# Retuning the per-slot tensor-engine budget that spreads projection and feed-forward matmuls over the scan's 32 slots

A Trainium2 kernel in raw Bass, reviewed for correctness before it was run.

## The reference

~~~python
import numpy as np
import jax
import jax.numpy as jnp
def _softmax(x, axis=-1):
    return jax.nn.softmax(x, axis=axis)
def _gelu(x):
    return jax.nn.gelu(x, approximate=True)
def _silu(x):
    return jax.nn.silu(x)
def _sigmoid(x):
    return jax.nn.sigmoid(x)
def _layernorm(x, axis=-1, eps=1e-05):
    m = jnp.mean(x, axis=axis, keepdims=True)
    v = jnp.var(x, axis=axis, keepdims=True)
    return (x - m) / jnp.sqrt(v + eps)
def _scatter_add(tgt, idx, src, axis=0):
    return tgt.at[idx].add(src)
def _segment_sum(src, seg, n):
    return jax.ops.segment_sum(src, seg, n)
kernel_name = 'mk_lm_tower_d1_tok_ids2048_r4_3226a8'
def setup_inputs(seed: int=0):
    np.random.seed(seed)
    _w = jnp.asarray
    def _rec_inputs():
        import jax
        import jax.numpy as jnp
        _rk = jax.random.key(seed)
        x = jax.random.randint(jax.random.fold_in(_rk, 1), (2, 2048), 0, 168, jnp.int32)
        return x
    x = _rec_inputs()
    def _L0_tok_setup():
        import jax, jax.numpy as jnp
        import numpy as np
        NUM_SLOTS = 168
        NUM_CATS = 512
        BATCH, SEQ = (128, 200)
        key = jax.random.key(seed)
        k1, k2 = jax.random.split(key)
        inputs_hour = jax.random.randint(k1, (BATCH, SEQ), 0, NUM_SLOTS)
        catid_time_matrix = jax.random.normal(k2, (NUM_SLOTS, NUM_CATS), dtype=jnp.float32)
        return {'inputs_hour': inputs_hour, 'catid_time_matrix': catid_time_matrix}
    _L0_tok_all = _L0_tok_setup()
    _L0_tok_in = {k: v for k, v in _L0_tok_all.items() if k in ('catid_time_matrix',)}
    del _L0_tok_all
    def _L0_attn_setup():
        import jax, jax.numpy as jnp
        import numpy as np
        D_MODEL = 512
        STATE = 16
        KCONV = 4
        EXPAND = 2
        D_INNER = D_MODEL * EXPAND
        EPS = 1e-05
        def _silu(v):
            return v * jax.nn.sigmoid(v)
        key = jax.random.key(seed)
        ks = jax.random.split(key, 10)
        s = 0.02
        x = jax.random.normal(ks[0], (2, 512, D_MODEL), dtype=jnp.float32)
        norm_w = jnp.ones((D_MODEL,), jnp.float32)
        in_proj_w = jax.random.normal(ks[1], (D_INNER * 2, D_MODEL), jnp.float32) * s
        conv_w = jax.random.normal(ks[2], (D_INNER, 1, KCONV), jnp.float32) * s
        conv_b = jnp.zeros((D_INNER,), jnp.float32)
        x_proj_w = jax.random.normal(ks[3], (STATE * 2 + 1, D_INNER), jnp.float32) * s
        dt_w = jax.random.normal(ks[4], (D_INNER, 1), jnp.float32) * s
        dt_b = jnp.zeros((D_INNER,), jnp.float32)
        A_log = jnp.log(jnp.broadcast_to(jnp.arange(1, STATE + 1, dtype=jnp.float32)[None, :], (D_INNER, STATE)))
        D_param = jnp.ones((D_INNER,), jnp.float32)
        out_proj_w = jax.random.normal(ks[5], (D_MODEL, D_INNER), jnp.float32) * s
        return {'x': x, 'norm_w': norm_w, 'in_proj_w': in_proj_w, 'conv_w': conv_w, 'conv_b': conv_b, 'x_proj_w': x_proj_w, 'dt_w': dt_w, 'dt_b': dt_b, 'A_log': A_log, 'D_param': D_param, 'out_proj_w': out_proj_w}
    _L0_attn_all = _L0_attn_setup()
    _L0_attn_in = {k: v for k, v in _L0_attn_all.items() if k in ('norm_w', 'in_proj_w', 'conv_w', 'conv_b', 'x_proj_w', 'dt_w', 'dt_b', 'A_log', 'D_param', 'out_proj_w')}
    del _L0_attn_all
    def _L0_ffn_setup():
        import jax, jax.numpy as jnp
        import numpy as np
        HIDDEN = 512
        INTER = 1376
        LUT_SIZE = 16
        def _ghost_linear(x, idx, lut):
            w = lut[idx]
            return jnp.einsum('bsh,oh->bso', x, w)
        key = jax.random.key(seed)
        k_x, k_lut, k_g, k_u, k_d = jax.random.split(key, 5)
        x = jax.random.normal(k_x, (2, 1024, HIDDEN), dtype=jnp.float32)
        lut = jax.random.normal(k_lut, (LUT_SIZE,), dtype=jnp.float32) * 0.02
        gate_idx = jax.random.randint(k_g, (INTER, HIDDEN), 0, LUT_SIZE, dtype=jnp.int32)
        up_idx = jax.random.randint(k_u, (INTER, HIDDEN), 0, LUT_SIZE, dtype=jnp.int32)
        down_idx = jax.random.randint(k_d, (HIDDEN, INTER), 0, LUT_SIZE, dtype=jnp.int32)
        return {'x': x, 'lut': lut, 'gate_idx': gate_idx, 'up_idx': up_idx, 'down_idx': down_idx}
    _L0_ffn_all = _L0_ffn_setup()
    _L0_ffn_in = {k: v for k, v in _L0_ffn_all.items() if k in ('lut', 'gate_idx', 'up_idx', 'down_idx')}
    del _L0_ffn_all
    return {'x': x, 'L0_tok_catid_time_matrix': _L0_tok_in['catid_time_matrix'], 'L0_attn_norm_w': _L0_attn_in['norm_w'], 'L0_attn_in_proj_w': _L0_attn_in['in_proj_w'], 'L0_attn_conv_w': _L0_attn_in['conv_w'], 'L0_attn_conv_b': _L0_attn_in['conv_b'], 'L0_attn_x_proj_w': _L0_attn_in['x_proj_w'], 'L0_attn_dt_w': _L0_attn_in['dt_w'], 'L0_attn_dt_b': _L0_attn_in['dt_b'], 'L0_attn_A_log': _L0_attn_in['A_log'], 'L0_attn_D_param': _L0_attn_in['D_param'], 'L0_attn_out_proj_w': _L0_attn_in['out_proj_w'], 'L0_ffn_lut': _L0_ffn_in['lut'], 'L0_ffn_gate_idx': _L0_ffn_in['gate_idx'], 'L0_ffn_up_idx': _L0_ffn_in['up_idx'], 'L0_ffn_down_idx': _L0_ffn_in['down_idx']}
def reference(x, L0_tok_catid_time_matrix, L0_attn_norm_w, L0_attn_in_proj_w, L0_attn_conv_w, L0_attn_conv_b, L0_attn_x_proj_w, L0_attn_dt_w, L0_attn_dt_b, L0_attn_A_log, L0_attn_D_param, L0_attn_out_proj_w, L0_ffn_lut, L0_ffn_gate_idx, L0_ffn_up_idx, L0_ffn_down_idx):
    import jax
    import jax.numpy as jnp
    def _L0_tok_ref(inputs_hour, catid_time_matrix):
        import jax, jax.numpy as jnp
        import numpy as np
        NUM_SLOTS = 168
        NUM_CATS = 512
        BATCH, SEQ = (128, 200)
        probs = jax.nn.softmax(catid_time_matrix, axis=1)
        return probs[inputs_hour]
    def _L0_attn_ref(x, norm_w, in_proj_w, conv_w, conv_b, x_proj_w, dt_w, dt_b, A_log, D_param, out_proj_w):
        import jax, jax.numpy as jnp
        import numpy as np
        D_MODEL = 512
        STATE = 16
        KCONV = 4
        EXPAND = 2
        D_INNER = D_MODEL * EXPAND
        EPS = 1e-05
        def _silu(v):
            return v * jax.nn.sigmoid(v)
        residual = x
        xn = x * jax.lax.rsqrt(jnp.mean(x * x, axis=-1, keepdims=True) + EPS) * norm_w
        xz = jnp.einsum('bld,ed->ble', xn, in_proj_w)
        x_inner, z = jnp.split(xz, 2, axis=-1)
        xc = jnp.transpose(x_inner, (0, 2, 1))
        xc = jax.lax.conv_general_dilated(xc, conv_w, window_strides=(1,), padding=[(KCONV - 1, 0)], dimension_numbers=('NCH', 'OIH', 'NCH'), feature_group_count=D_INNER)
        xc = xc + conv_b[None, :, None]
        xc = _silu(jnp.transpose(xc, (0, 2, 1)))
        x_ssm = jnp.einsum('bld,ed->ble', xc, x_proj_w)
        dt = jax.nn.softplus(x_ssm[..., -1:] * dt_w[:, 0] + dt_b)
        B_p = x_ssm[..., :STATE]
        C_p = x_ssm[..., STATE:2 * STATE]
        A = -jnp.exp(A_log)
        batch = x.shape[0]
        h0 = jnp.zeros((batch, D_INNER, STATE), x.dtype)
        def step(h, inp):
            dt_t, B_t, C_t, u_t = inp
            dA = jnp.exp(dt_t[..., None] * A)
            h = dA * h + (dt_t * u_t)[..., None] * B_t[:, None, :]
            y_t = jnp.sum(h * C_t[:, None, :], axis=-1) + D_param * u_t
            return (h, y_t)
        seq_first = lambda a: jnp.swapaxes(a, 0, 1)
        _, ys = jax.lax.scan(step, h0, (seq_first(dt), seq_first(B_p), seq_first(C_p), seq_first(xc)))
        y = jnp.swapaxes(ys, 0, 1)
        y = y * _silu(z)
        return jnp.einsum('ble,de->bld', y, out_proj_w) + residual
    def _L0_ffn_ref(x, lut, gate_idx, up_idx, down_idx):
        import jax, jax.numpy as jnp
        import numpy as np
        HIDDEN = 512
        INTER = 1376
        LUT_SIZE = 16
        def _ghost_linear(x, idx, lut):
            w = lut[idx]
            return jnp.einsum('bsh,oh->bso', x, w)
        gate = _ghost_linear(x, gate_idx, lut)
        up = _ghost_linear(x, up_idx, lut)
        h = jax.nn.silu(gate) * up
        return _ghost_linear(h, down_idx, lut)
    h = _L0_tok_ref(x, L0_tok_catid_time_matrix)
    h = h + _L0_attn_ref(_layernorm(h, axis=-1), L0_attn_norm_w, L0_attn_in_proj_w, L0_attn_conv_w, L0_attn_conv_b, L0_attn_x_proj_w, L0_attn_dt_w, L0_attn_dt_b, L0_attn_A_log, L0_attn_D_param, L0_attn_out_proj_w)
    h = h + _L0_ffn_ref(_layernorm(h, axis=-1), L0_ffn_lut, L0_ffn_gate_idx, L0_ffn_up_idx, L0_ffn_down_idx)
    return h
_drawn_inputs = setup_inputs
def setup_inputs(seed=0):
    import zlib
    import numpy as np
    out = dict(_drawn_inputs(seed))
    spreads = {'L0_attn_norm_w': (1.0, 0.6),
     'L0_attn_conv_b': (0.0, 0.578),
     'L0_attn_dt_b': (0.0, 0.8),
     'L0_attn_D_param': (1.0, 0.6)}
    factors = {'L0_attn_in_proj_w': 4.103,
     'L0_attn_conv_w': 8.0,
     'L0_attn_x_proj_w': 8.0,
     'L0_attn_dt_w': 8.0,
     'L0_attn_A_log': 8.0,
     'L0_attn_out_proj_w': 4.009,
     'L0_ffn_lut': 8.0}
    for name, (base, spread) in spreads.items():
        noise = np.random.default_rng([zlib.crc32(name.encode()), seed]).standard_normal(out[name].shape)
        drawn = base * np.exp(spread * noise) if base else spread * noise
        out[name] = jnp.asarray(drawn.astype(out[name].dtype))
    for name, factor in factors.items():
        out[name] = (out[name] * factor).astype(out[name].dtype)
    return out
~~~

## The kernel before

This version passed the check below.

Parts that the change does not touch are left out, as marked.

~~~python
from contextlib import ExitStack
import concourse.bass as bass
from concourse import mybir
F32 = mybir.dt.float32
BF16 = mybir.dt.bfloat16
I32 = mybir.dt.int32
ALU = mybir.AluOpType
ACT = mybir.ActivationFunctionType
AX_X = mybir.AxisListType.X
P = 128
V = 168
V1 = V - P
DM = 512
DK = DM // P
DI = 1024
ET = DI // P
NS = 16
TOK = 4096
SEQ = 2048
LUTN = 16
FF = 1376
OT = (FF + P - 1) // P
WTILES = 3 * OT
EPS = 1e-5
TA = 512
HALO = 3
NA = TOK // TA
WPC = (WTILES - 1) // NA
TB = 256
NB = TOK // TB
CPB = SEQ // TB
TBB = TB // P
QN = 4
GQ = NS // QN
QUADS = ET * GQ
PAIRS = ET // 2
QP = 2 * GQ
NG = 3
ND = 3
SHARE = 2.95
FIRST_FREE = [-3, -1, -2]
GU0 = 15
NF = 3
LAG = 2
CB, CZ, CX = 0, DM, DM + DI
CT = DM + 2 * DI
def quad(q):
    return 2 * (q // QP) + q % 2, (q % QP) // 2
def last_user(q, n):
    return q - n if q >= n else max(u for u in range(QUADS) if u % n == q % n) - QUADS
def plan():
    pe, act, dve, pool = ({s: [] for s in range(QUADS)} for _ in range(4))
    for p in range(-1, PAIRS - 1):
        s = QP * p + QP
        act[s + 1] += [("yT", p)]
        act[s + QP - 2] += [("du", p + 1)]
        pe[s + QP - 2] += [("du", p + 1)]
        s = (1, 13, 21, 28)[p + 1]
        pe[s] += [("yb", p)]
        dve[s + 2] += [("fin", p)]
    for p, s in enumerate([11, 18, 23, 26]):
        pe[s] += [("sz", p)]
        act[s + 2] += [("szc", p)]
    for tb, s in enumerate([10, 12]):
        pe[s] += [("xt", tb)]
    pieces = [("op", 0, n) for n in range(6)] + [("gu", -1, n) for n in range(4)]
    pieces += [("op", 0, n) for n in (6, 7)] + [("op", 1, n) for n in range(8)]
    pieces += [("dn", tb, n) for tb in range(TBB) for n in range(OT)]
    pieces += [("gu", o, n) for o in range(OT - 1) for n in range(4)]
    small = {"sz": 1.0, "du": 0.5, "yb": 0.5, "xt": 0.5}
    last, room = {}, 0.0
    for s in range(QUADS):
        room += SHARE - sum(small[t[0]] for t in pe[s])
        while pieces and room > 0 and (pieces[0][:2] != ("gu", 0) or s >= GU0):
            t = pieces.pop(0)
            pe[s] += [t]
            last[t[:2]] = s
            room -= 1
        room = min(room, 0.5)
    assert not pieces
    for tb in range(TBB):
        s = last["op", tb]
        act[s + 2] += [("h2", tb)]
        dve[s + 3] += [("stats", tb)]
        pool[s + 5] += [("rstd", tb)]
        dve[s + 5] += [("norm", tb)]
        act[(10, 12)[tb] + 2] += [("xnT", tb)]
        s = last["dn", tb]
        dve[s + 2] += [("out", tb)]
        act[s + 4] += [("store", tb)]
        act[s + 10] += [("keep", tb)]
    dve[last["op", 1] + 1] += [("onehot",)]
    for o in range(-1, OT - 1):
        s = last["gu", o]
        if s + 2 < QUADS:
            act[s + 2] += [("tanh", o)]
        else:
            act[1].insert(0, ("tanh", o - OT))
        if s + 3 < QUADS:
            pool[s + 3] += [("mid", o)]
        else:
            pool[3].insert(0, ("mid", o - OT))
    return pe, act, dve, pool
PE_PLAN, ACT_PLAN, DVE_PLAN, POOL_PLAN = plan()
PARTS = {"op": ET, "dn": OT, "gu": 4}
def wanted(t, scan, ffn):
    if t[0] in ("yb", "yT", "fin"):
        return scan or (ffn and t[1] < 0)
    if t[0] in ("onehot", "du", "sz", "szc"):
        return scan
    if t[0] in ("dn", "out", "store") or t[0] in ("gu", "tanh", "mid") and t[1] < 0:
        return True
    return ffn
def bank_uses(scan, ffn):
    seq = []
    for s in range(QUADS):
        for t in PE_PLAN[s]:
            if t[0] != "du" and wanted(t, scan, ffn) and t[:2] not in seq:
                seq.append(t[:2])
    return seq
def beside(e):
    return range(LUTN // ET * e, LUTN // ET * (e + 1))
def slot(plan, step):
    return [s for s in range(QUADS) if step in plan[s]][0]
def released(use):
    name, n = use
    step, plan = {"op": ("h2", ACT_PLAN), "xt": ("xnT", ACT_PLAN), "gu": ("tanh", ACT_PLAN), "dn": ("out", DVE_PLAN),
                  "yb": ("fin", DVE_PLAN), "sz": ("szc", ACT_PLAN)}[name]
    if name == "gu" and (step, n - OT) in sum(plan.values(), []):
        return QUADS + slot(plan, (step, n - OT))
    return slot(plan, (step, n))
class Banks:
    KINDS = {"loop": (True, True), "ffn": (False, True), "down": (False, False)}
    def __init__(self, turn):
        self.turn = turn
        self.seq, self.banks = self.assign(turn)
        self.turn_before = {"loop": "loop", "ffn": "loop", "down": "ffn"}[turn]
        self.before = self.assign(self.turn_before)
        self.done, self.done_before = self.finished(self.seq), self.finished(self.before[0])
    @staticmethod
    def finished(seq):
        return [t[:2] for s in range(QUADS) for t in PE_PLAN[s]
                if t[:2] in seq and (t[0] not in PARTS or t[2] == PARTS[t[0]] - 1)]
    def assign(self, turn):
        seq, banks, free = bank_uses(*self.KINDS[turn]), [], FIRST_FREE[:]
        for use in seq:
            b = free.index(min(free))
            banks.append(b)
            free[b] = released(use)
        return seq, banks
    def bank(self, use):
        if use not in self.seq:
            return self.before[1][self.before[0].index((use[0], use[1] + OT))]
        return self.banks[self.seq.index(use)]
    def filled(self, k, use):
        full = len(bank_uses(True, True))
        if use not in self.seq:
            return full * k + self.done_before.index((use[0], use[1] + OT)) + 1
        n = self.done.index(use) + 1
        if self.turn == "down":
            return full * k + len(self.before[0]) + n
        return full * k + (full + n)
    def previous(self, use):
        n = self.seq.index(use)
        b = self.banks[n]
        for m in range(n - 1, -1, -1):
            if self.banks[m] == b:
                return self.seq[m], 0
        seq, banks = self.before
        return [u for u, c in zip(seq, banks) if c == b][-1], 1
def lm_tower_kernel(nc, ids_a, ids_b, table, norm_w, in_wT, conv_w, conv_b, xp_wT, dt_w, dt_b, a_log,
                    d_par, out_wT, lut, widx, out):
    chan = nc.dram_tensor("chan", [P, ET, 2, TOK + TB], F32, kind="Internal").ap()
    bc = nc.dram_tensor("bc", [2 * NS, TOK], F32, kind="Internal").ap()
    with ExitStack() as ctx:
        def sb(name, shape, dt):
            return ctx.enter_context(nc.sbuf_tensor(name, shape, dt))
        def sem(name):
            return ctx.enter_context(nc.semaphore(name))
        ffw = sb("ffw", [P, WTILES, DM], F32)
        outw = sb("outw", [P, ET, DM], F32)
        part = sb("part", [P, 3, CX], BF16)
        pack = sb("pack", [P, CX], BF16)
        a_neg = sb("a_neg", [P, ET * NS], F32)
        dpar = sb("dpar", [P, ET], F32)
        ident = sb("ident", [P, P], F32)
        rows = sb("rows", [P, 2], F32)
        eps_e = sb("eps_e", [P, 1], F32)
        state = sb("state", [P, ET * NS], F32)
        work = sb("work", [P, 28720], F32)
        psum = ctx.enter_context(nc.psum_tensor("psum", [P, 8, 512], F32))
        class Region:
            def __init__(self, at=0):
                self.at = at
            def cut(self, shape, dt=F32):
                n = 1
                for d in shape:
                    n *= d
                words = (n * (2 if dt == BF16 else 4) + 3) // 4
                assert self.at + words <= 28720, self.at + words
                v = work[:, self.at:self.at + words]
                self.at += words
                if dt != F32:
                    v = v.bitcast(dt)
                    v = v[:, 0:n]
                if len(shape) == 2:
                    v = v.rearrange("p (a b) -> p a b", b=shape[1])
                elif len(shape) == 3:
                    v = v.rearrange("p (a b c) -> p a b c", b=shape[1], c=shape[2])
                return v
        ra = Region()
        u_sb = ra.cut([ET, TA])
        soft = ra.cut([ET, TA])
        relu = ra.cut([ET, TA])
        ra.at = 16384
        xpart = ra.cut([3, DI], BF16)
        xpack = ra.cut([DI], BF16)
        xpw = ra.cut([ET, 2 * NS + 1])
        pick = ra.cut([P])
        idsa = ra.cut([TA + HALO], I32)
        stage_a_buffers = ra.at
        oha = ra.cut([2, TA + HALO + 1], BF16)
        acc = [ra.cut([TA]) for _ in range(2)]
        pre = [ra.cut([TA]) for _ in range(2)]
        bcs = ra.cut([TA])
        widx_sb = [ra.cut([DM], I32) for _ in range(2)]
        prod = [ra.cut([DM]) for _ in range(4)]
        ra.at = max(ra.at, stage_a_buffers + 2 * DM + DK * V + 2 * DM + 3 * CT // 2 + 32)
        lut_sb = ra.cut([LUTN])
        cw = ra.cut([ET, 4])
        cb = ra.cut([ET])
        dtw = ra.cut([ET])
        dtb = ra.cut([ET])
        nw = ra.cut([DK])
        row_i = ra.cut([2], I32)
        rt = Region()
        inw = rt.cut([DK, 2 * DI])
        full = rt.cut([2, CT])
        rest = rt.cut([CT])
        rs2 = Region(stage_a_buffers)
# ... lines 241 to 341 left out
        VT = ((0, P), (1, V1))
# ... lines 343 to 1025 left out
def kernel(x, L0_tok_catid_time_matrix, L0_attn_norm_w, L0_attn_in_proj_w, L0_attn_conv_w, L0_attn_conv_b,
# ... lines 1027 to 1062 left out
    args = [nc.dram_tensor(n, a.shape, mybir.dt.from_np(a.dtype), kind="ExternalInput").ap()
            for n, a in arrays.items()]
    out = nc.dram_tensor("out", (TOK + LAG * TB, DM), F32, kind="ExternalOutput").ap()
# ... lines 1066 to 1069 left out
~~~

## The change

`plan()` deals 82 matmul pieces (output projection, gate/up, down) into the 32 slots of a scan trip and derives the ScalarE, VectorE and Pool follow-up steps from the slot where each group ends. `SHARE` is the piece budget that a slot receives, less the small PE jobs already placed there. Lowering it slightly spreads the gate/up matmuls more evenly towards the end of the trip, leaving TensorE more slack beside the scan. The bank rotation and completion counts are recomputed from the plan.

~~~diff
--- before.py
+++ after.py
@@ -36,9 +36,9 @@
 PAIRS = ET // 2
 QP = 2 * GQ
 NG = 3
 ND = 3
-SHARE = 2.95
+SHARE = 2.91
 FIRST_FREE = [-3, -1, -2]
 GU0 = 15
 NF = 3
 LAG = 2
~~~

## The check

The check is the build for the chip, then a run in the instruction-level simulator with its race detector on. The run must end, and the outputs must be finite and agree with the reference within bounds. The ways it can end:

A. it passes
B. a data race: two accesses to the same memory (SBUF, PSUM or DRAM) that nothing orders, a PSUM bank conflict among them
C. a semaphore race: a wait that different increments can meet, or an increment or clear that is not ordered with a wait and can change what the wait sees
D. deadlock or hang: instructions wait on each other for ever, whether the build finds the cycle, the simulator stops, or the run times out
E. NaN or inf turns up in an output or on the way
F. wrong values: finite, but they differ from the reference by more than the check allows
G. a read of memory that was never written or still holds another tile's data, or an access out of bounds
H. the build refuses the kernel: no space, an operand or instruction that the hardware rules do not allow, or a check of the builder such as low-precision accumulation
I. the chip stops the program with an error

## The review, before the run

**Does the plan still close?** The small PE jobs cost 9.0 per trip. The cumulative budget through slot 30 is 31·2.91 − 9 = 81.21, so piece 82 is still issued in slot 30, as before. `assert not pieces` holds. By slot 14 only 40 pieces are out, so the `GU0 = 15` gate never stalls the queue.

**Which groups move?** The last slots of `op` (3, 6), `dn` (10, 15) and `gu -1` (3) are unchanged. So `h2`, `stats`, `rstd`, `norm`, `out`, `store`, `keep` and `onehot` stay put. The last slots of `gu` 0 to 9 go from 16,17,19,21,22,24,25,27,28,30 to 16,18,19,21,23,24,26,27,29,30. Groups 1, 4, 6 and 8 each slip by one slot.

**PSUM banks, loop turn.**
- The assignment is identical through `yb 0`, where the free list is [17,14,15].
- After that: gu0 b1, gu1 b2, sz1 b0, gu2 b1, gu3 b0, yb1 b2, gu4 b1, sz2 b0, gu5 b2, gu6 b0, sz3 b1, gu7 b2, yb2 b0, gu8 b1, gu9 b2.
- `yb 2` now precedes `gu 8` in the sequence.
- In this changed stretch no use needs a release from a slot later than its own. The tightest are gu3 at 20 after `szc 1` at 20, sz2 at 23 after `tanh 3` at 23, and gu8 at 28 after `szc 3` at 28. Same-slot waits of this kind already existed: gu2 at 18 waits on `tanh 0` at 18.
- The final free list is [30,31,33]. The next trip takes b0, b2, b1 through `FIRST_FREE`, and `previous()` looks up the real last user. The wrap is safe if the release waits use it.

**Bank fill counts.** `finished()` follows the order of last pieces, and `filled()` counts in that order. There are still 25 fills per loop trip.

**ffn and down turns.** They are recomputed by the same code. In the ffn turn gu7 takes b0, gu8 b2 and gu9 b1. The down turn uses gu-1 b0, dn0 b2, dn1 b1. No new ordering problem shows.

**ACT order.** `tanh 8` moves from slot 30 to 31 and is still inside the trip. Only `tanh -2` is deferred to `act[1]`, so tanh order stays monotone.

**Least trusted place: Pool.** `gu 8` now ends in slot 29, so `s + 3 < QUADS` fails (32). `mid 8` becomes `("mid", -3)` in `pool[3]`, where it used to run in slot 31. Both deferred steps use `pool[3].insert(0, ...)`, so the order is `mid -2`, then `mid -3`, which is no longer increasing. Three assumptions in code not shown could break:
- A count by formula for `mid 8` could be met by `mid -2`, or by the previous trip's last mid. The down matmul would then read that row with no direct edge, which is a race. Pool FIFO order and `mid -1` in slot 6 may still order it transitively, since dn0 starts in slot 7.
- If the staging ring is indexed by the raw label, tanh 8 and mid -3 may use different slots, giving wrong values. Reducing modulo `OT` first avoids this.
- In trip 0, `mid -3` reads staging that no `tanh 8` has written. The result should fall in the extra `LAG * TB` rows of `out`, but NaN could appear.

GpSimd has no PSUM access, per the Trainium skill's PSUM page. The mid step must therefore read an SBUF staging copy, and its deferral does not extend a bank's lifetime. `released` names tanh as the gu release, which agrees.

In favour of passing, the visible helpers search the plan rather than assume a deferral. `released` tests `(step, n - OT) in sum(plan.values(), [])`, and tanh and mid decide their deferral independently. `wanted` admits any negative mid. This suggests that differing tanh and mid labels were anticipated, although the hidden Pool code does not confirm it.

Numerics, shapes and SBUF allocation are untouched.

Chances: A 41%, B 19%, C 3%, D 6%, E 6%, F 16%, G 4%, H 4%, I 1%.

Forecast: A

## The result

The version read memory that it had not written, or went out of bounds.

~~~text
RuntimeError: Attempt to read data for sbuf tensor work (id: 16) accessed memory that's partially uninitialized
~~~

## The repair

A later version passed the same check. Against the failing version:

~~~diff
--- before.py
+++ after.py
@@ -88,23 +88,21 @@
         s = last["dn", tb]
         dve[s + 2] += [("out", tb)]
         act[s + 4] += [("store", tb)]
         act[s + 10] += [("keep", tb)]
     dve[last["op", 1] + 1] += [("onehot",)]
     for o in range(-1, OT - 1):
         s = last["gu", o]
         if s + 2 < QUADS:
             act[s + 2] += [("tanh", o)]
+            pool[min(s + 3, QUADS - 1)] += [("mid", o)]
         else:
             act[1].insert(0, ("tanh", o - OT))
-        if s + 3 < QUADS:
-            pool[s + 3] += [("mid", o)]
-        else:
             pool[3].insert(0, ("mid", o - OT))
     return pe, act, dve, pool
 PE_PLAN, ACT_PLAN, DVE_PLAN, POOL_PLAN = plan()
 PARTS = {"op": ET, "dn": OT, "gu": 4}
 def wanted(t, scan, ffn):
     if t[0] in ("yb", "yT", "fin"):
         return scan or (ffn and t[1] < 0)
     if t[0] in ("onehot", "du", "sz", "szc"):
         return scan
~~~

## Why

**The lines.** `plan()` decides twice, with two thresholds, whether the follow-up of a gate/up group stays in the trip: `if s + 2 < QUADS:` for `tanh` and `if s + 3 < QUADS:` for `mid`. With `QUADS` = 32 they disagree for one value only, a group that ends in slot 29.

**The arithmetic.** While pieces remain and the `GU0` gate is idle, the pieces issued by the end of slot s are the ceiling of `SHARE`·(s+1) minus the small jobs so far. `gu 8` is complete at piece 42 + 4·9 = 78. Through slot 28 the small jobs cost 8.5.

- At 2.95 the budget is 85.55 − 8.5 = 77.05, so piece 78 goes out in slot 28. `tanh 8` is in slot 30 and `mid 8` in slot 31.
- At 2.91 it is 84.39 − 8.5 = 75.89, so only 76 pieces are out. Slot 29 reaches 78.8, and `gu 8` ends there. `tanh 8` is in `act[31]`, but the mid becomes `pool[3].insert(0, ("mid", o - OT))`, that is `("mid", -3)`.

`gu 9` ends in slot 30 under both values, so both its steps are deferred under one label, -2. The passing version therefore never ran a split pair.

**The read.** The plan now holds a `mid -3` and no `tanh -3`. `wanted` admits every negative mid: `t[0] in ("gu", "tanh", "mid") and t[1] < 0` returns True. In the first trip the only `tanh` planned before Pool's slot 3 is `tanh -2`, in slot 1. `tanh 8`, which should produce the operand, comes in slot 31 of that trip. If the staging is a ring, `mid -3` selects its entry by raw label or by label modulo `OT`. In each scheme `tanh -2` wrote another entry. Either way no planned `tanh` has written the operand by then; which bytes of `work` earlier stages wrote is in omitted code.

This fits a refused read of the SBUF tensor `work`. Pool cannot read PSUM (the Trainium skill, "PSUM — Partial Sum Buffer"), so mid takes its operand from SBUF.

**The repair.** It puts both steps under the single test `s + 2 < QUADS`. The line `pool[min(s + 3, QUADS - 1)] += [("mid", o)]` clamps `mid 8` from slot 32 to slot 31, the slot it had before the change. The line `pool[3].insert(0, ("mid", o - OT))`, now under the tanh's `else`, defers a mid only together with its tanh. Every mid then has a tanh of the same label in the same trip.

This cures the cause: no fill of `work` is added, and the read itself is gone. All changed lines belong to it. The repair leaves `SHARE = 2.91` alone, so the value is sound and only exposed the split. `mid 8` and `tanh 8` now share slot 31, so Pool must wait for ScalarE within that slot. The wait is in code left out above, and the passing run covers it.

**Not settled.** The message names neither the instruction, the trip nor the bytes. How the first trip feeds `tanh -2` and `mid -2`, and whether the negative steps are skipped by name there, is in omitted code. Whether the split would have been right in later trips was not run.

## On a chip

Nothing shown says that the chip refuses such a read, so Pool would probably compute on whatever those bytes of `work` hold. From the code, the first trip's result may fall in the extra `LAG * TB` rows of `out` and do no harm, but if the staging entry is chosen from the raw label, later trips would use the wrong group's data. Neither was run.

## The review in hindsight

The review found the spot and the mechanism: `gu 8` in slot 29, the mid relabelled -3, and "In trip 0, `mid -3` reads staging that no `tanh 8` has written." That sentence describes letter G. It was followed by "NaN could appear", and G received 4%, with A as the forecast.

The step that went wrong is "This suggests that differing tanh and mid labels were anticipated". It rested on `wanted` admitting any negative mid, on `released` searching the plan, and on tanh and mid deciding their deferral independently, which is the split itself. For a gate/up group `released` looks only for the tanh, so it says nothing about mids. `wanted` admits `mid -3` in every turn, the first trip's included, without asking for a `tanh -3`, so it gave no support for passing.

Two visible checks would have decided more. The tests `s + 2 < QUADS` and `s + 3 < QUADS` differ only at s = 29, and at 2.95 no group ended there, so the passing run gave no evidence for a split pair. Listing the labels shows deferred tanhs {-2} and deferred mids {-2, -3}: a consumer with no producer of that label before it in the first trip.

The slot arithmetic, the reversed order in `pool[3]` and the bank assignments were right and useful. The list of tightest waits was incomplete: gu4 at 21 after `tanh 2` at 21, for one, is also a same-slot wait.

## What to carry to other kernels

When a tuning constant feeds a generated schedule, recompute the schedule and list, for each producer and consumer step, its label and trip. Look for pairs whose wrap-around is decided by separate thresholds, and for the one slot value where they disagree. A passing run under the old constant says nothing about that value if no step landed on it. Then walk the first trip: a step deferred from "the previous trip" needs its operand written before it, and an operand that nobody has written is an uninitialised read even if its result would be thrown away.
